# Start of the kernel: loading and mixing of the first conditioning-weight block, with the PE warm-up

A Trainium2 kernel in raw Bass, reviewed for correctness before it was run.

## The reference

~~~python
import numpy as np
import jax
import jax.numpy as jnp
def _softmax(x, axis=-1):
    return jax.nn.softmax(x, axis=axis)
def _gelu(x):
    return jax.nn.gelu(x, approximate=True)
def _silu(x):
    return jax.nn.silu(x)
def _sigmoid(x):
    return jax.nn.sigmoid(x)
def _layernorm(x, axis=-1, eps=1e-05):
    m = jnp.mean(x, axis=axis, keepdims=True)
    v = jnp.var(x, axis=axis, keepdims=True)
    return (x - m) / jnp.sqrt(v + eps)
def _scatter_add(tgt, idx, src, axis=0):
    return tgt.at[idx].add(src)
def _segment_sum(src, seg, n):
    return jax.ops.segment_sum(src, seg, n)
kernel_name = 'mk_adaln_ffn_d2_seqx_r4_cb9d26'
def setup_inputs(seed: int=0):
    np.random.seed(seed)
    _w = jnp.asarray
    def _rec_inputs():
        import jax
        import jax.numpy as jnp
        _rk = jax.random.key(seed)
        x = 7.22e-05 + 1 * jax.random.normal(jax.random.fold_in(_rk, 1), (4, 512, 256), jnp.float32)
        _lenS = 512 - jax.random.randint(jax.random.fold_in(_rk, 7), (4,), 0, max(1, 512 // 4) + 1, jnp.int32)
        _lenS2 = 512 - jax.random.randint(jax.random.fold_in(_rk, 8), (4,), 0, max(1, 512 // 4) + 1, jnp.int32)
        cond_8 = jax.random.uniform(jax.random.fold_in(_rk, 11), (4, 8), jnp.float32, 0.0, 0.999837)
        return (x, cond_8)
    x, cond_8 = _rec_inputs()
    def _L0_cond_setup():
        import jax, jax.numpy as jnp
        import numpy as np
        key = jax.random.key(seed)
        k1, k2, k3, k4, k5 = jax.random.split(key, 5)
        B, N, T, O, G = (32, 64, 256, 256, 8)
        x = jax.random.normal(k1, (B, N, T), dtype=jnp.float32)
        y = jax.random.uniform(k2, (B, G), dtype=jnp.float32)
        weight = jax.random.normal(k3, (G, O, T), dtype=jnp.float32) * (1.0 / np.sqrt(T))
        mask = jax.random.uniform(k4, (O, T), dtype=jnp.float32)
        bias = jax.random.normal(k5, (O,), dtype=jnp.float32)
        return {'x': x, 'y': y, 'weight': weight, 'mask': mask, 'bias': bias}
    _L0_cond_all = _L0_cond_setup()
    _L0_cond_in = {k: v for k, v in _L0_cond_all.items() if k in ('weight', 'mask', 'bias')}
    del _L0_cond_all
    def _L0_ffn_setup():
        import jax, jax.numpy as jnp
        import numpy as np
        K_TOP = 2
        key = jax.random.key(seed)
        k1, k2, k3 = jax.random.split(key, 3)
        B, S, H, E = (4, 512, 256, 8)
        hidden_states = jax.random.normal(k1, (B, S, H), dtype=jnp.float32)
        router_w = jax.random.normal(k2, (E, H), dtype=jnp.float32) * 0.02
        expert_weights = jax.random.normal(k3, (E, H, H), dtype=jnp.float32) * 0.02
        return {'hidden_states': hidden_states, 'router_w': router_w, 'expert_weights': expert_weights}
    _L0_ffn_all = _L0_ffn_setup()
    _L0_ffn_in = {k: v for k, v in _L0_ffn_all.items() if k in ('router_w', 'expert_weights')}
    del _L0_ffn_all
    def _L1_cond_setup():
        import jax, jax.numpy as jnp
        import numpy as np
        R = 16
        ALPHA = 32.0
        SCALING = ALPHA / R
        key = jax.random.key(seed)
        ks = jax.random.split(key, 6)
        B, T, C, O, E = (16, 375, 256, 256, 8)
        x = jax.random.normal(ks[0], (B, T, C), dtype=jnp.float32)
        w = jax.random.uniform(ks[1], (B, E), dtype=jnp.float32)
        W_base = jax.random.normal(ks[2], (O, C), dtype=jnp.float32) * 0.02
        b_base = jax.random.normal(ks[3], (O,), dtype=jnp.float32) * 0.02
        As = jax.random.normal(ks[4], (E, R, C), dtype=jnp.float32) * 0.02
        Bs = jax.random.normal(ks[5], (E, O, R), dtype=jnp.float32) * 0.02
        return {'x': x, 'w': w, 'W_base': W_base, 'b_base': b_base, 'As': As, 'Bs': Bs}
    _L1_cond_all = _L1_cond_setup()
    _L1_cond_in = {k: v for k, v in _L1_cond_all.items() if k in ('W_base', 'b_base', 'As', 'Bs')}
    del _L1_cond_all
    def _L1_ffn_setup():
        import jax, jax.numpy as jnp
        import numpy as np
        B, L, D = (4, 512, 256)
        E, K, S = (8, 2, 2)
        F = 352
        SCALE = 1.0
        INIT = 0.02
        def _swiglu(x, wg, wu, wd):
            return jax.nn.silu(x @ wg) * (x @ wu) @ wd
        key = jax.random.key(seed)
        ks = jax.random.split(key, 8)
        return {'hidden_states': jax.random.normal(ks[0], (B, L, D), jnp.float32), 'gate_w': jax.random.normal(ks[1], (D, E), jnp.float32) * INIT, 'exp_gate': jax.random.normal(ks[2], (E, D, F), jnp.float32) * INIT, 'exp_up': jax.random.normal(ks[3], (E, D, F), jnp.float32) * INIT, 'exp_down': jax.random.normal(ks[4], (E, F, D), jnp.float32) * INIT, 'sh_gate': jax.random.normal(ks[5], (S, D, F), jnp.float32) * INIT, 'sh_up': jax.random.normal(ks[6], (S, D, F), jnp.float32) * INIT, 'sh_down': jax.random.normal(ks[7], (S, F, D), jnp.float32) * INIT}
    _L1_ffn_all = _L1_ffn_setup()
    _L1_ffn_in = {k: v for k, v in _L1_ffn_all.items() if k in ('gate_w', 'exp_gate', 'exp_up', 'exp_down', 'sh_gate', 'sh_up', 'sh_down')}
    del _L1_ffn_all
    return {'x': x, 'cond_8': cond_8, 'L0_cond_weight': _L0_cond_in['weight'], 'L0_cond_mask': _L0_cond_in['mask'], 'L0_cond_bias': _L0_cond_in['bias'], 'L0_ffn_router_w': _L0_ffn_in['router_w'], 'L0_ffn_expert_weights': _L0_ffn_in['expert_weights'], 'L1_cond_W_base': _L1_cond_in['W_base'], 'L1_cond_b_base': _L1_cond_in['b_base'], 'L1_cond_As': _L1_cond_in['As'], 'L1_cond_Bs': _L1_cond_in['Bs'], 'L1_ffn_gate_w': _L1_ffn_in['gate_w'], 'L1_ffn_exp_gate': _L1_ffn_in['exp_gate'], 'L1_ffn_exp_up': _L1_ffn_in['exp_up'], 'L1_ffn_exp_down': _L1_ffn_in['exp_down'], 'L1_ffn_sh_gate': _L1_ffn_in['sh_gate'], 'L1_ffn_sh_up': _L1_ffn_in['sh_up'], 'L1_ffn_sh_down': _L1_ffn_in['sh_down']}
def reference(x, cond_8, L0_cond_weight, L0_cond_mask, L0_cond_bias, L0_ffn_router_w, L0_ffn_expert_weights, L1_cond_W_base, L1_cond_b_base, L1_cond_As, L1_cond_Bs, L1_ffn_gate_w, L1_ffn_exp_gate, L1_ffn_exp_up, L1_ffn_exp_down, L1_ffn_sh_gate, L1_ffn_sh_up, L1_ffn_sh_down):
    import jax
    import jax.numpy as jnp
    def _L0_cond_ref(x, y, weight, mask, bias):
        import jax, jax.numpy as jnp
        import numpy as np
        masked_w = weight * mask[None, :, :]
        w_bot = jnp.einsum('bg,got->bot', y, masked_w)
        return jnp.einsum('bnt,bot->bno', x, w_bot) + bias
    def _L0_ffn_ref(hidden_states, router_w, expert_weights):
        import jax, jax.numpy as jnp
        import numpy as np
        K_TOP = 2
        B, S, H = hidden_states.shape
        x = hidden_states.reshape(-1, H)
        logits = x @ router_w.T
        probs = jax.nn.softmax(logits, axis=-1)
        topk_vals, topk_idx = jax.lax.top_k(probs, K_TOP)
        topk_w = topk_vals / (topk_vals.sum(-1, keepdims=True) + 1e-06)
        expert_out = jnp.einsum('nh,eho->eno', x, expert_weights)
        combined = jnp.take_along_axis(expert_out.transpose(1, 0, 2), topk_idx[:, :, None], axis=1)
        combined = combined.transpose(1, 0, 2)
        remap_bias = jnp.take_along_axis(probs, topk_idx, axis=1).T[:, :, None]
        weights = topk_w.T[:, :, None]
        out = ((combined + remap_bias) * weights).sum(axis=0)
        return out.reshape(B, S, H)
    def _L1_cond_ref(x, w, W_base, b_base, As, Bs):
        import jax, jax.numpy as jnp
        import numpy as np
        R = 16
        ALPHA = 32.0
        SCALING = ALPHA / R
        out = jnp.einsum('btc,oc->bto', x, W_base) + b_base
        h = jnp.einsum('btc,erc->bter', x, As)
        lora = jnp.einsum('bter,eor,be->bto', h, Bs, w)
        return out + lora * SCALING
    def _L1_ffn_ref(hidden_states, gate_w, exp_gate, exp_up, exp_down, sh_gate, sh_up, sh_down):
        import jax, jax.numpy as jnp
        import numpy as np
        B, L, D = (4, 512, 256)
        E, K, S = (8, 2, 2)
        F = 352
        SCALE = 1.0
        INIT = 0.02
        def _swiglu(x, wg, wu, wd):
            return jax.nn.silu(x @ wg) * (x @ wu) @ wd
        Bx, Lx, Dx = hidden_states.shape
        x = hidden_states.reshape(-1, Dx)
        T = x.shape[0]
        shared = jnp.zeros_like(x)
        for i in range(sh_gate.shape[0]):
            shared = shared + _swiglu(x, sh_gate[i], sh_up[i], sh_down[i])
        logits = x @ gate_w
        probs = jax.nn.softmax(logits.astype(jnp.float32), axis=-1)
        w, sel = jax.lax.top_k(probs, K)
        w = w / jnp.sum(w, axis=-1, keepdims=True)
        w = w.astype(hidden_states.dtype)
        Wte = jnp.zeros((T, exp_gate.shape[0]), hidden_states.dtype)
        Wte = Wte.at[jnp.arange(T)[:, None], sel].add(w)
        routed = jnp.zeros_like(x)
        for e in range(exp_gate.shape[0]):
            routed = routed + Wte[:, e:e + 1] * _swiglu(x, exp_gate[e], exp_up[e], exp_down[e])
        out = shared + SCALE * routed
        return out.reshape(Bx, Lx, Dx)
    x = x + _L0_ffn_ref(_L0_cond_ref(x, cond_8, L0_cond_weight, L0_cond_mask, L0_cond_bias), L0_ffn_router_w, L0_ffn_expert_weights)
    x = x + _L1_ffn_ref(_L1_cond_ref(x, cond_8, L1_cond_W_base, L1_cond_b_base, L1_cond_As, L1_cond_Bs), L1_ffn_gate_w, L1_ffn_exp_gate, L1_ffn_exp_up, L1_ffn_exp_down, L1_ffn_sh_gate, L1_ffn_sh_up, L1_ffn_sh_down)
    return x
_drawn_inputs = setup_inputs
def setup_inputs(seed=0):
    import zlib
    import numpy as np
    out = dict(_drawn_inputs(seed))
    spreads = {}
    factors = {}
    for name, (base, spread) in spreads.items():
        noise = np.random.default_rng([zlib.crc32(name.encode()), seed]).standard_normal(out[name].shape)
        drawn = base * np.exp(spread * noise) if base else spread * noise
        out[name] = jnp.asarray(drawn.astype(out[name].dtype))
    for name, factor in factors.items():
        out[name] = (out[name] * factor).astype(out[name].dtype)
    return out
~~~

## The kernel before

This version passed the check below.

Parts that the change does not touch are left out, as marked.

~~~python
from contextlib import ExitStack
import concourse.bass as bass
from concourse import mybir
ALU = mybir.AluOpType
ACT = mybir.ActivationFunctionType
AX = mybir.AxisListType
F32 = mybir.dt.float32
F16 = mybir.dt.float16
I32 = mybir.dt.int32
P = 128
HI, LO = 0, 1
PASSES = ((HI, HI), (LO, HI), (HI, LO))
SWB = 64.0
SH0 = SWB
SX = 8.0
SW = 64.0
SWC = 32.0
SH1 = SX * SWC
SA = 512.0
LORA_SCALE = 2.0
EPS_TOPK = 1e-6
FAR = 1e30
def build_program(nc, small, xT, x, wc, mask, w0, wbase, lora_a, lora_b, w1, out):
    B, _, KT, S = xT.shape
    D = KT * P
    N = B * S
    GH = wc.shape[0]
    TQ = wc.shape[3]
    Q = P // TQ
    E = 2 * w0.shape[0]
    NT = N // P
    TPB = S // P
    PAIRS = E // 2
    PW = 2 * D
    NP, _, PIECE = w1.shape
    FT = 3
    NEXP = E + 2
    FLAT = NP * PIECE
    WE = FLAT // NEXP
    F = (WE - FT * D) // (2 * KT)
    FS = [min(P, F - P * f) for f in range(FT)]
    SHARED = NEXP - E
    SHARES = 8
    K_TOP = 2
    HALF = P // 2
    TILES = ((N * K_TOP + E * (HALF - 1)) // HALF + 1) // 2
    FULL = (N * K_TOP // HALF - E) // 2
    OWNERS = FULL + 2 * (TILES - FULL)
    PAD = E
    MIXED = TILES - FULL
    CYCLE = TILES // (MIXED + 1)
    TURNS = MIXED - 1
    TWO = NT // 2
    SF = SHARED * F
    REST = SF % P
    ST = SF // P + 1
    SR = [P] * (ST - 1) + [REST]
    DOWN_PASSES = [((HI, HI), (LO, HI), (HI, LO))] * (ST - 1) + [((HI, HI), (HI, LO))]
    EARLY = 3 * ST - 2
    DOWN = {ST + 1: 0, EARLY - 1: 1, 3 * ST: 2}
    WARM = 8
    FILL = 4
    DIRECT = (0, 2)
    HALVED = (2, 3)
    SCALED = [n for n in range(K_TOP * B) if n not in DIRECT]
    FIRST_SUM = 2
    ROW = 2 * D
    DUMMY = 3 * P
    ENTRIES = K_TOP * NT
    token_store = nc.dram_tensor("token_store", (N, ROW), F16).ap()
    results = nc.dram_tensor("results", (DUMMY + K_TOP * N, D), F32).ap()
    with ExitStack() as ctx:
        def sb(name, shape, dt, where=ctx):
            return where.enter_context(nc.sbuf_tensor(name, shape, dt))
        def sem(name):
            return ctx.enter_context(nc.semaphore(name))
        def flat(ap):
            return ap.rearrange("p a b -> p (a b)")
        xrow = sb("xrow", [P, NT, ROW], F16)
        own_gu = xrow[:].rearrange("p t w -> p (t w)")[:, 0:2 * KT * 2 * F].rearrange("p (a w) -> p a w", a=2)
        own_dn = xrow[:].rearrange("p t w -> p (t w)")[:, 2 * KT * 2 * F:2 * WE].rearrange("p (a w) -> p a w", a=2)
        hs = sb("hs", [P, 2, KT, N], F16)
        x1 = sb("x1", [P, NT, D], F32)
        w1s = sb("w1s", [P, 2, FLAT], F16)
        wls = sb("wls", [P, B, 2, KT, D], F16)
        rs = sb("rs", [P, 2, KT, 2, E], F16)
        tiny = sb("tiny", [P, small.shape[1]], F32)
        ends = [0, GH * B, GH * B + 2 * KT, GH * B + 2 * KT + 2 * KT * E, small.shape[1]]
        ycol, b_in, rin, ercol = (tiny[:, a:b] for a, b in zip(ends, ends[1:]))
        b_in = b_in.rearrange("p (l k) -> p l k", l=2)
        rin = rin.rearrange("p (l k e) -> p l k e", l=2, k=KT)
        stack = sb("stack", [P, Q], F32)
        mix = sb("mix", [P, GH * B, Q], F32)
        er_sc = sb("er_sc", [P, B], F32)
        b_sc = sb("b_sc", [P, 2, KT], F32)
        ident = sb("ident", [P, P], F32)
        ident16 = sb("ident16", [P, P], F16)
        before = sb("before", [P, P], F16)
        ones16 = sb("ones16", [P, P], F16)
        lane16 = sb("lane16", [P, P], F16)
        tile16 = sb("tile16", [P, TILES], F16)
        order16 = sb("order16", [P, ENTRIES], F16)
        lane = sb("lane", [P, 1], F32)
        dummy = sb("spare", [P, TILES], F32)
        slot_hi = sb("slot_hi", [P, ENTRIES], F32)
        slot_lo = sb("slot_lo", [P, ENTRIES], F32)
        inv = sb("inv", [P, 2, TILES], F32)
# ... lines 108 to 134 left out
        exp_warm = sb("exp_warm", [1, 1], F32)
        warm = sb("warm", [P, 512], F16)
        xs = xrow[:].rearrange("p t (a k n) -> p t a k n", a=2, k=KT)
        l0 = ExitStack()
        w0s = sb("w0s", [P, 2, KT, E * D], F16, l0)
        first = ExitStack()
        mask_in = sb("mask_in", [P, KT * D], F32, first)
        wacc = sb("wacc", [P, B, KT * D], F32, first)
        first.close()
        second = ExitStack()
        piece = sb("piece", [P, 2, PIECE], F32, second)
# ... lines 146 to 163 left out
        hot_hi = wls[:].rearrange("p b a k d -> p (b a k d)")[:, 0:ENTRIES * 2 * TILES].rearrange(
            "p (n a i) -> p n a i", n=ENTRIES, a=2)
        wc_in = x1[:].rearrange("p a b -> p (a b)").rearrange("p (h k q w) -> p h k q w", h=GH, k=KT, q=TQ)
        w0_in = [w1s[:, hl, FLAT - (n + 1) * 2 * KT * PW:FLAT - n * 2 * KT * PW].bitcast(F32)
                 .rearrange("p (k w) -> p k w", k=KT) for hl in range(2) for n in range(2)]
# ... lines 169 to 172 left out
        YW = 2 * K_TOP * TPB * D
        yg = [yg0[:]] + [w1s[:, HI, FLAT - (n + 1) * YW:FLAT - n * YW].bitcast(F32)
                         .rearrange("p (k t d) -> p k t d", k=K_TOP, t=TPB) for n in range(B - 1)]
        bank = [ctx.enter_context(nc.psum_tensor(f"bank{i}", [P, 512], F32)) for i in range(8)]
        bank16 = [b[:].bitcast(F16) for b in bank]
        names = (
# ... lines 179 to 186 left out
            "s_mix",
            "s_mixed",
            "s_wacc",
            "s_wahi",
# ... lines 191 to 223 left out
            "s_wllo",
            "s_tr",
            "s_trhi",
            "s_trlo",
            "s_rt",
            "s_rows",
            "s_sel",
            "s_rank",
            "s_idx",
            "s_ranked",
            "s_even",
            "s_hot",
            "s_slots",
            "s_lanes",
            "s_inv",
            "s_taken",
            "s_rowid",
            "s_gu",
            "s_sil",
            "s_prod",
            "s_ahi",
            "s_alo",
            "s_dn",
            "s_acc",
            "s_own_gu",
            "s_own_dn",
            "s_ra",
            "s_rx",
            "s_rg",
            "s_ru",
            "s_rsil",
            "s_rprod",
            "s_rhi",
            "s_rlo",
            "s_rc",
            "s_rcx",
            "s_rd",
            "s_ry",
            "s_w1",
            "s_scaled",
            "s_cmb",
            "s_out",
        )
        sm = {n: sem(n) for n in names}
        s_wc = [sem(f"s_wc{c}") for c in range(GH * KT)]
        s_x1 = [sem(f"s_x1{c}") for c in range(2)]
        s_xin = [sem(f"s_xin{c}") for c in range(B)]
        s_w0in = [sem(f"s_w0in{c}") for c in range(PAIRS)]
        s_piece = [sem(f"s_piece{c}") for c in range(NP)]
        s_row = [sem(f"s_row{c}") for c in range(2)]
        s_put = [sem(f"s_put{c}") for c in range(2)]
        s_yg = [[sem(f"s_yg{c}{k}") for k in range(K_TOP)] for c in range(B)]
        PARTS = [slice(0, TPB), slice(TPB, 2 * TPB), slice(2 * TPB, NT)]
        LORA = {1: 0, 2: 1, 4: 2, 6: 3}
        ALL = slice(0, NT)
        block = ctx.enter_context(nc.Block())
        def w_gu(hl, k, g, f):
            full = SF - REST
            o = k * 2 * SF + (g * full + f * P if f < ST - 1 else 2 * full)
            return w1s[:, hl, o:o + (P if f < ST - 1 else 2 * REST)]
        def w_dn(hl, f):
            o = KT * 2 * SF + f * D
            return w1s[:, hl, o:o + D]
        def chunk(c, hl):
            return xs[:, c * TPB:(c + 1) * TPB, hl].rearrange("p t k n -> p k t n")
        def unit(i):
            return i // ST, (0, ST - 1, *range(1, ST - 1))[i % ST] if i // ST == 1 else i % ST
        def side(i):
            return i % 2
        def h_bank(i):
            return bank[(i + 4) % 6 if i < B * KT else 4 + i % 2]
        def lora_bank(b):
            return bank[7 if b < 2 else 4]
        def turned():
            return bank[6][:, 0:2 * D].rearrange("p (t k n) -> p t k n", t=2, k=KT)
        def known(i):
            return not isinstance(i, int) or 0 <= i < TILES
        def again(i):
            return not isinstance(i, int) or i >= 2
        def mixed(i):
            return i % CYCLE == 2 and i < MIXED * CYCLE
        def slot_tile(i):
            return FULL + i // CYCLE if mixed(i) else i - min((i + 1) // CYCLE, MIXED)
        def owner(i):
            return FULL + 2 * (i // CYCLE) if mixed(i) else slot_tile(i)
        def landed(i, par):
            return i * 8 + (16 - 8 * par)
        def run_tiles(eng, step, ahead):
            for s in range(-2, 3):
                step(s, s % 2)
            pairs = (TILES - 3 - ahead) // 2
            with eng.Fori(0, pairs) as j:
                step(j * 2 + 3, 1)
                step(j * 2 + 4, 0)
            for s in range(3 + 2 * pairs, TILES):
                step(s, s % 2)
        @block.sync
        def _(sp):
            sp.dma_start(tiny[:], small).then_inc(sm["s_small"], 16)
            for k in range(KT):
                for h in range(GH):
                    sp.dma_start(wc_in[:, h, k], wc[h, k]).then_inc(s_wc[h * KT + k], 16)
            sp.dma_start(mask_in[:], mask).then_inc(sm["s_mask"], 16)
            def load_x(c):
                sp.dma_start(x_in[c], xT[c]).then_inc(s_xin[c], 16)
            def load_w0(j):
                sp.dma_start(w0_in[j], w0[j]).then_inc(s_w0in[j], 16)
            load_x(0)
            load_x(1)
            load_w0(0)
            load_x(2)
            load_x(3)
            load_w0(1)
            sp.wait_ge(sm["s_mixed"], B)
            sp.dma_start(x1[:, 0:TPB], x[0]).then_inc(s_x1[0], 16)
            load_w0(2)
            load_w0(3)
            for c in range(1, B):
                sp.dma_start(x1[:, c * TPB:(c + 1) * TPB], x[c]).then_inc(s_x1[1], 16)
            sp.wait_ge(sm["s_h"], B * KT)
            sp.dma_start(la[:], lora_a).then_inc(sm["s_lw"], 16)
            sp.dma_start(lb[:], lora_b).then_inc(sm["s_lw"], 16)
            sp.dma_start(wb_in[:], wbase).then_inc(sm["s_lw"], 16)
            def keep(c):
                sp.wait_ge(sm["s_rows"], (c + 1) * TPB)
                sp.dma_start(token_store[c * S:(c + 1) * S, :].rearrange("(t p) w -> p t w", p=P),
                             xrow[:, c * TPB:(c + 1) * TPB]).then_inc(sm["s_tok"], 16)
            for i in range(NP):
                if i >= 2:
                    sp.wait_ge(sm["s_pclo"], i - 1)
                sp.dma_start(piece[:, i % 2], w1[i]).then_inc(s_piece[i], 16)
                if i in (8, 12):
                    keep(i // 4 - 2)
            keep(2)
            keep(3)
            sp.wait_ge(sm["s_idx"], 1)
            sp.wait_ge(sm["s_tok"], 16 * B)
            sp.wait_ge(sm["s_pclo"], NP)
            for n in range(MIXED):
                at = nc.values_load_multi_w_load_instructions(
                    te[0:1, FULL + 2 * n + 1:FULL + 2 * n + 2], engines=(nc.sync.engine,), min_val=SHARED * WE,
                    max_val=(NEXP - 1) * WE,
                    skip_runtime_bounds_check_because="the table's entries are clamped where it is made")[1][0]
                if n:
                    sp.wait_ge(sm["s_ru"], CYCLE * n - 1)
                sp.dma_start(own_gu, w1s[:, :, bass.ds(at, KT * 2 * F)]).then_inc(sm["s_own_gu"], 16)
                if n:
                    sp.wait_ge(sm["s_rd"], CYCLE * n - 1)
                else:
                    sp.wait_ge(sm["s_ra"], 3)
                sp.dma_start(own_dn, w1s[:, :, bass.ds(at + KT * 2 * F, FT * D)]).then_inc(sm["s_own_dn"], 16)
# ... lines 375 to 381 left out
            for c in range(B - 1):
                sp.wait_ge(sm["s_acc"], (c + 1) * TPB)
                sp.wait_ge(sm["s_cmb"], K_TOP * (c + 1))
                tiles = slice(c * TPB, (c + 1) * TPB)
                sp.dma_start(out[:, tiles], x1[:, tiles]).then_inc(sm["s_out"], 16)
            for t in range((B - 1) * TPB, NT):
# ... lines 388 to 391 left out
        def _(pool):
# ... lines 393 to 398 left out
            link(nc.gpsimd.affine_select(out=ident[:], in_=ident[:], compare_op=ALU.not_equal, fill=1.0, base=0,
                                         pattern=[[-1, P]], channel_multiplier=1))
            nc.gpsimd.iota(lane16[:], [[1, P]], base=0, channel_multiplier=0, allow_small_or_imprecise_dtypes=True)
            nc.gpsimd.iota(tile16[:], [[1, TILES]], base=0, channel_multiplier=0,
                           allow_small_or_imprecise_dtypes=True)
            nc.gpsimd.iota(order16[:], [[1, ENTRIES]], base=DUMMY // P, channel_multiplier=0,
                           allow_small_or_imprecise_dtypes=True)
            nc.gpsimd.iota(lane[:], [[0, 1]], base=0, channel_multiplier=1, allow_small_or_imprecise_dtypes=True)
            nc.gpsimd.iota(dummy[:, 0:FULL], [[0, FULL // 2], [P, 2]], base=0, channel_multiplier=1,
                           allow_small_or_imprecise_dtypes=True)
            nc.gpsimd.iota(dummy[:, FULL:], [[0, MIXED]], base=2 * P, channel_multiplier=1,
                           allow_small_or_imprecise_dtypes=True)
            nc.gpsimd.iota(rank_e[:], [[-1, E]], base=E, channel_multiplier=0, allow_small_or_imprecise_dtypes=True)
            nc.gpsimd.iota(tile_no[:, 0:FULL], [[2, FULL], [0, 2 * E]], base=0, channel_multiplier=0,
                           allow_small_or_imprecise_dtypes=True)
            nc.gpsimd.iota(tile_no[:, FULL:], [[1, OWNERS - FULL], [0, 2 * E]], base=2 * FULL, channel_multiplier=0,
                           allow_small_or_imprecise_dtypes=True)
            nc.gpsimd.memset(scan[:], 0.0)
            nc.gpsimd.memset(sel16[:], 0.0)
# ... lines 418 to 422 left out
            for j in range(PAIRS):
                pool.wait_ge(sm["s_w0sc"], j + 1)
                for k in range(KT):
                    for n in range(PW // P):
                        at = slice(j * PW + n * P, j * PW + (n + 1) * P)
                        ins = nc.gpsimd.tensor_tensor(w0s[:, LO, k, at], w0_in[j][:, k, n * P:(n + 1) * P],
                                                      w0s[:, HI, k, at], ALU.subtract)
                ins.then_inc(sm["s_w0lo"], 1)
            for i in range(NP):
                pool.wait_ge(sm["s_pcsc"], i + 1)
                for n in range(SHARES):
                    part = slice(n * PIECE // SHARES, (n + 1) * PIECE // SHARES)
                    at = slice(i * PIECE + part.start, i * PIECE + part.stop)
                    ins = nc.gpsimd.tensor_tensor(w1s[:, LO, at], piece[:, i % 2, part], w1s[:, HI, at], ALU.subtract)
                ins.then_inc(sm["s_pclo"], 1)
            pool.wait_ge(sm["s_pclo"], NP)
# ... lines 439 to 461 left out
        def _(act):
# ... lines 463 to 532 left out
            for m in range(TWO):
# ... lines 534 to 562 left out
                split_piece(2 * m + 1)
            def scaled(o, part):
                c, k = SCALED[o] // K_TOP, SCALED[o] % K_TOP
                act.wait_ge(s_yg[c][k], 16)
# ... lines 567 to 570 left out
            def shared_act(i):
                (c, f), p = unit(i), side(i)
                M = SR[f]
# ... lines 574 to 626 left out
        def _(dve):
# ... lines 628 to 639 left out
            def masked(b):
                dve.wait_ge(sm["s_mixed"], b + 1)
                nc.vector.scalar_tensor_tensor(wacc[:, b], bank[b][:], SWB, mask_in[:], ALU.mult,
                                               ALU.mult).then_inc(sm["s_wacc"], 1)
            nc.vector.memset(warm[:], 0.0).then_inc(sm["s_warm"], 1)
            dve.wait_ge(sm["s_pool"], 2)
            link(nc.vector.tensor_reduce(stack[:], ident[:].rearrange("p (q m) -> p m q", m=Q), AX.X, ALU.add))
# ... lines 647 to 685 left out
            def second(tiles):
                link(nc.vector.scalar_tensor_tensor(t2[:, tiles], oh1[:, tiles], -FAR, lg[:, tiles], ALU.mult, ALU.add))
                top(t2[:, tiles], M2, oh2, tiles)
                link(nc.vector.tensor_tensor(t1[:, tiles], oh1[:, tiles], oh2[:, tiles], ALU.add))
            def shares0(part, tiles):
                dve.wait_ge(sm["s_exp"], part + 1)
                nc.vector.tensor_reduce(SUM[:, tiles], ex[:, tiles], AX.X, ALU.add)
                link(nc.vector.tensor_tensor(t1[:, tiles], ex[:, tiles], t1[:, tiles], ALU.mult))
# ... lines 694 to 699 left out
            def bias0(tiles):
# ... lines 701 to 703 left out
                nc.vector.scalar_tensor_tensor(BIAS[:, tiles], S2[:, tiles], SH0 * SW, SUM[:, tiles], ALU.mult,
                                               ALU.mult).then_inc(sm["s_r0"], 1)
            def take_logits(layer, part, tiles):
                dve.wait_ge(sm["s_log"], 5 if layer else part + 1)
                at = bank[6 + layer][:, 2 * tiles.start * E:2 * tiles.stop * E].rearrange("p (t a e) -> p t e a", a=2, e=E)
                nc.vector.tensor_reduce(lg[:, tiles], at, AX.X, ALU.add).then_inc(sm["s_lg"], 1)
                dve.wait_ge(sm["s_lg"], 3 * layer + part + 1)
            dve.wait_ge(sm["s_const"], 1)
            take_logits(0, 0, PARTS[0])
# ... lines 713 to 841 left out
            def hot_lanes(k):
                dve.wait_ge(sm["s_pclo"], NP)
                for n in range(k * ENTRIES // 8, (k + 1) * ENTRIES // 8):
                    nc.vector.tensor_scalar(hot_lo[:, n], lane16[:], slot_lo[:, n:n + 1], None, ALU.is_equal)
            def hot_tiles(step, part=0):
                n = slice(part * NT, (part + 1) * NT)
                shape = [P, NT, TILES]
# ... lines 849 to 872 left out
            def tile_experts(step):
# ... lines 874 to 892 left out
                nc.vector.tensor_copy(te8[:, :, 1, 2:4], full[:, 1:TURNS + 1, 0:2]).then_inc(sm["s_idx"], 1)
            def combine(n, part=range(TPB)):
                c, k = n // K_TOP, n % K_TOP
                if c < B - 1:
# ... lines 897 to 899 left out
                if n in DIRECT:
                    dve.wait_ge(sm["s_w1"], 1)
                    dve.wait_ge(s_yg[c][k], 16)
                    for q in part:
                        t = c * TPB + q
                        ins = nc.vector.scalar_tensor_tensor(x1[:, t], yg[c][:, k, q], (W1, W2)[k][:, t:t + 1],
                                                             x1[:, t], ALU.mult, ALU.add)
                else:
                    dve.wait_ge(sm["s_scaled"], SCALED.index(n) * TPB + part[-1] + 1)
                    tiles = slice(c * TPB + part[0], c * TPB + part[-1] + 1)
                    ins = nc.vector.tensor_tensor(x1[:, tiles], x1[:, tiles], yg[c][:, k, part[0]:part[-1] + 1], ALU.add)
                if part[-1] == TPB - 1:
                    ins.then_inc(sm["s_cmb"], 1)
            def shared_dve(i, between=None):
                (c, f), p = unit(i), side(i)
                M = SR[f]
                up = bank[2 * p + 1][0:M] if f < ST - 1 else bank[2 * p][0:M]
                dve.wait_ge(sm["s_sil"], i + 1)
                if i >= 2:
# ... lines 919 to 926 left out
                dve.wait_ge(sm["s_ahi"], i + 1)
                low = acts[:, c % 2, f, LO] if f < ST - 1 else acts[REST:2 * REST, c % 2, f, HI]
                nc.vector.tensor_tensor(low, prod[0:M, p], acts[0:M, c % 2, f, HI],
                                        ALU.subtract).then_inc(sm["s_alo"], 1)
# ... lines 931 to 935 left out
            def accumulate(c):
                if c == B - 1:
                    dve.wait_ge(sm["s_cmb"], B * K_TOP)
                for q in range(TPB):
                    t = c * TPB + q
                    if c == 0 and q < 2:
                        hot_lanes(2 * q)
                        hot_lanes(2 * q + 1)
                    if c == 1 and q == TPB - 2:
                        first_rows()
                    dve.wait_ge(sm["s_dn"], t + 1)
                    nc.vector.scalar_tensor_tensor(x1[:, t], bank[4 + q][:, 0:D], 1.0 / (SA * SW), x1[:, t],
                                                   ALU.mult, ALU.add).then_inc(sm["s_acc"], 1)
                    if c == 1:
                        for n in ((0,), (), (1,), (2, 3))[q]:
                            shares1(n)
                    if c == 2 and q == 1:
                        combine(0, range(TPB // 2))
                    if c == 2 and q == 2:
                        combine(0, range(TPB // 2, TPB))
            tr_lo(TWO - 1)
# ... lines 957 to 976 left out
            def step(s, par):
# ... lines 978 to 987 left out
                i = s + 2
                if known(i) and again(i):
                    dve.wait_ge(sm["s_ra"], i + 1)
                    dve.wait_ge(sm["s_ru"], i - 1)
                    nc.vector.tensor_copy(rT[:, par].rearrange("p a k n -> p (a k n)").bitcast(F32),
                                          bank[4][:, 0:D]).then_inc(sm["s_rx"], 1)
                i = s + 1
                if known(i):
                    dve.wait_ge(sm["s_ru"], i + 1)
                    dve.wait_ge(sm["s_rsil"], i + 1)
                    nc.vector.scalar_tensor_tensor(prod[:, q, 0:F], bank[2 * q + 1][:, 0:F], SA / (SH1 * SW),
                                                   sil[:, q, 0:F], ALU.mult, ALU.mult).then_inc(sm["s_rprod"], 1)
                    dve.wait_ge(sm["s_rhi"], i + 1)
                    nc.vector.tensor_tensor(ract[:, q, LO], prod[:, q, 0:F], ract[:, q, HI],
                                            ALU.subtract).then_inc(sm["s_rlo"], 1)
            dve.wait_ge(sm["s_ahi"], EARLY)
            run_tiles(dve, step, 2)
            step(TILES, TILES % 2)
            for i in range(EARLY, B * ST):
                n = FIRST_SUM + i - 3 * ST - 1
                shared_dve(i, (lambda: combine(n, range(TPB // 2))) if i > 3 * ST else None)
                if i > 3 * ST:
                    combine(n, range(TPB // 2, TPB))
                if i in DOWN:
                    accumulate(DOWN[i])
                if i == 3 * ST:
                    combine(1)
            for n in range(FIRST_SUM + B * ST - 3 * ST - 1, B * K_TOP):
                combine(n)
            accumulate(B - 1)
        @block.tensor
        def _(pe):
            def group(out_ap, terms, s=None):
                for i, (l, r) in enumerate(terms):
                    mm = nc.tensor.matmul(out_ap, l, r, start=(i == 0), stop=(i == len(terms) - 1))
                if s is not None:
                    mm.then_inc(sm[s], 1)
                return mm
            def pair(outs, upper, lower, s):
                for i in range(len(upper)):
                    for out_ap, terms in zip(outs, (upper, lower)):
                        l, r = terms[i]
                        mm = nc.tensor.matmul(out_ap, l, r, start=(i == 0), stop=(i == len(terms) - 1))
                mm.then_inc(sm[s], 1)
            pe.wait_ge(sm["s_warm"], 1)
            for _ in range(WARM):
                nc.tensor.matmul(bank[0][:], warm[:, 0:P], warm[:], start=True, stop=True)
            for _ in range(FILL):
                nc.tensor.matmul(bank[0][:, 0:P], warm[:, 0:P], warm[:, 0:P], start=True, stop=True)
            pe.wait_ge(sm["s_mix"], 1)
            for k in range(KT):
                for h in range(GH):
                    pe.wait_ge(s_wc[h * KT + k], 16)
                    for b in range(B):
                        for q in range(TQ):
                            mm = nc.tensor.matmul(bank[b][q * Q:(q + 1) * Q, k * D:(k + 1) * D], mix[:, h * B + b],
                                                  wc_in[:, h, k, q], start=(h == 0), stop=(h == GH - 1))
                        if h == GH - 1 and k == KT - 1:
                            mm.then_inc(sm["s_mixed"], 1)
            def project0_16(c):
                for o in range(KT):
                    i = c * KT + o
                    if i >= 6:
                        pe.wait_ge(sm["s_hlo"], i - 5)
                    group(h_bank(i)[:], [(wacc16[c][:, a, k * D + o * P:k * D + (o + 1) * P], x16[c][:, b, k])
                                         for k in range(KT) for a, b in PASSES], "s_h")
            def project0(c):
                for o in range(KT):
                    i = c * KT + o
                    if i >= 6:
                        pe.wait_ge(sm["s_hlo"], i - 5)
                    group(h_bank(i)[:], [(wacc[:, c, k * D + o * P:k * D + (o + 1) * P], x_in[c][:, k])
                                         for k in range(KT)], "s_h")
            def project1(c):
                for o in range(KT):
                    i = B * KT + c * KT + o
                    pe.wait_ge(sm["s_hlo"], i - 1)
                    group(h_bank(i)[:].rearrange("p (t n) -> p t n", n=P),
                          [(wls[:, c, a, k, o * P:(o + 1) * P], xs[:, c * TPB:(c + 1) * TPB, b, k])
                           for k in range(KT) for a, b in PASSES], "s_h")
            def logits(layer, c):
                pe.wait_ge(sm["s_hlo"], (layer * B + c + 1) * KT)
                for t in range(c * TPB, (c + 1) * TPB):
                    mm = group(bank[6 + layer][:, 2 * t * E:2 * (t + 1) * E],
                               [(hs[:, a, k, t * P:(t + 1) * P], rs[:, layer, k].rearrange("p a e -> p (a e)"))
                                for k in range(KT) for a in (HI, LO)])
                if c % 2 == 1 or (layer == 0 and c == 0):
                    mm.then_inc(sm["s_log"], 1)
            for c in range(B):
                if c in HALVED:
                    pe.wait_ge(sm[f"s_xlo{c}"], 1)
                    pe.wait_ge(sm["s_walo"], HALVED.index(c) + 1)
                    project0_16(c)
                else:
                    pe.wait_ge(s_xin[c], 16)
                    pe.wait_ge(sm["s_wacc"], (1, 2)[c])
                    project0(c)
                if c == 1:
                    pe.wait_ge(sm["s_rsp"], 2)
                if c in (1, 2):
                    logits(0, c - 1)
            def lora(b):
                pe.wait_ge(sm["s_lbw"], b + 1)
                if b >= 1:
# ... lines 1092 to 1096 left out
                for k in range(KT):
                    mm = group(lora_bank(b)[:, k * D:(k + 1) * D],
                               [(las[:, x, k * P:(k + 1) * P], lbw[:, b % 2, y]) for x, y in PASSES])
                mm.then_inc(sm["s_lora"], 1)
            def transposes(m):
                pe.wait_ge(sm["s_comb"], (m + 1) * 2 * E)
                if m == 0:
                    pe.wait_ge(sm["s_bias"], 2)
                    pe.wait_ge(sm["s_lg"], 3)
                else:
                    pe.wait_ge(sm["s_trlo"], m)
                for a in range(2):
                    for k in range(KT):
                        o = (a * KT + k) * P
                        mm = nc.tensor.transpose(bank[6][:, o:o + P], x1[:, 2 * m + a, k * P:(k + 1) * P], ident[:])
                mm.then_inc(sm["s_tr"], 1)
            def token_rows(c, tiles):
                for t in range(c * TPB + tiles[0], c * TPB + tiles[1] + 1):
                    if t >= c * TPB + 2:
                        pe.wait_ge(sm["s_rows"], t - 1)
                    for a in range(2):
                        for k in range(KT):
                            o = (a * KT + k) * P
                            mm = nc.tensor.transpose(bank16[4 + t % 2][:, o:o + P], hs[:, a, k, t * P:(t + 1) * P],
                                                     ident16[:])
                    mm.then_inc(sm["s_rt"], 1)
            def layer1_input(c):
                pe.wait_ge(sm["s_trlo"], (c + 1) * TPB // 2)
# ... lines 1125 to 1129 left out
            for m in range(TWO):
                for j in range(PAIRS):
# ... lines 1132 to 1135 left out
                    for a in range(2):
# ... lines 1137 to 1140 left out
                        group(bank[n % 4][:], [(hs[:, x, k, t * P:(t + 1) * P], w0s[:, y, k, j * PW:(j + 1) * PW])
                                               for k in range(KT) for x, y in PASSES], "s_ffn")
                    if m in LORA and j == 0:
                        lora(LORA[m])
                    if m == 0 and j in (1, 2):
                        logits(0, 1 + j)
                    if j == 1 and m >= 1:
                        transposes(m - 1)
                    if m >= 3 and m % 2 == 1:
                        c = (m - 3) // 2
                        if j == 0:
# ... lines 1152 to 1158 left out
            def first_rows(i):
                pe.wait_ge(s_row[i % 2], landed(i, i % 2))
                pe.wait_ge(sm["s_prod"], EARLY - 1 + i)
                for a in range(2):
                    for k in range(KT):
                        o = (a * KT + k) * P
                        mm = nc.tensor.transpose(bank16[2 * i][:, o:o + P], rows[:, i % 2, o:o + P], ident16[:])
                mm.then_inc(sm["s_ra"], 1)
            def down(c, parts=(range(ST),)):
                for part in parts:
                    pe.wait_ge(sm["s_alo"], c * ST + part[-1] + 1)
                    for q in range(TPB):
                        if c == 1 and q == TPB - 2:
                            first_rows(0)
                            first_rows(1)
                        if part[0] == 0:
                            if c == 0:
                                pe.wait_ge(sm["s_rows"], NT)
                                if q == 2:
                                    pe.wait_ge(sm["s_ranked"], 1)
                            else:
                                pe.wait_ge(sm["s_acc"], (c - 1) * TPB + q + 1)
                                if q == TPB - 1:
# ... lines 1182 to 1187 left out
                        if part[-1] == ST - 1:
                            mm.then_inc(sm["s_dn"], 1)
            def gate_up(i, between=None):
                (c, f), p = unit(i), side(i)
# ... lines 1192 to 1197 left out
                for g in range(2 if f < ST - 1 else 1):
                    if g and between is not None:
                        transposes(between)
                    mm = group(bank[2 * p + g][0:P if f < ST - 1 else 2 * REST],
                               [(w_gu(a, k, g, f), hs[:, b, k, c * S:(c + 1) * S])
                                for k in range(KT) for a, b in PASSES])
                mm.then_inc(sm["s_gu"], 1)
            def ranks():
                pe.wait_ge(sm["s_sel"], 1)
# ... lines 1207 to 1211 left out
                for t in range(NT, 2 * NT):
                    mm = nc.tensor.matmul(bank[6][:, NT * E:NT * E + E], ones16[:], sel[:, t * E:(t + 1) * E],
                                          start=(t == NT), stop=(t == 2 * NT - 1))
                mm.then_inc(sm["s_rank"], 1)
            def inverse():
                pe.wait_ge(sm["s_hot"], 2)
                pe.wait_ge(sm["s_lanes"], 1)
                pe.wait_ge(sm["s_acc"], TPB)
                for n in range(ENTRIES):
                    mm = nc.tensor.matmul(bank[7][:, 0:2 * TILES], hot_lo[:, n],
                                          hot_hi[:, n].rearrange("p a i -> p (a i)"),
                                          start=(n == 0), stop=(n == ENTRIES - 1))
                mm.then_inc(sm["s_inv"], 1)
            def experts(ap):
                return nc.values_load_multi_w_load_instructions(
# ... lines 1227 to 1244 left out
            def turn_rows(i, par):
                pe.wait_ge(s_row[par], landed(i, par))
                for a in range(2):
                    for k in range(KT):
                        o = (a * KT + k) * P
                        mm = nc.tensor.transpose(bank16[4][:, o:o + P], rows[:, par, o:o + P], ident16[:])
                mm.then_inc(sm["s_ra"], 1)
            def step(s, par, down_at, gate_at, down_own=None, gate_own=None):
                q = 1 - par
# ... lines 1254 to 1276 left out
                if known(i):
                    pe.wait_ge(sm["s_rlo"], i + 1)
                    for f in range(FT):
                        for a in range(2):
                            o = (2 * f + a) * P
                            mm = nc.tensor.transpose(bank16[5][0:FS[f], o:o + P],
                                                     ract[:, par, a, f * P:f * P + FS[f]], ident16[:])
                    mm.then_inc(sm["s_rc"], 1)
                i = s + 2
                if known(i):
# ... lines 1287 to 1335 left out
def kernel(x, cond_8, L0_cond_weight, L0_cond_mask, L0_cond_bias, L0_ffn_router_w, L0_ffn_expert_weights,
# ... lines 1337 to 1342 left out
    N, KT = Bb * S, D // P
    E, R, _ = L1_cond_As.shape
    F = L1_ffn_exp_gate.shape[2]
    TQ = 4
# ... lines 1347 to 1389 left out
    aps = {n: nc.dram_tensor(n, a.shape, mybir.dt.from_np(a.dtype), kind="ExternalInput").ap()
           for n, a in ins.items()}
    out = nc.dram_tensor("out", (P, N // P, D), F32, kind="ExternalOutput").ap()
# ... lines 1393 to 1396 left out
~~~

## The change

The first conditioning-weight block is loaded in two halves along its `q` axis, so that the tensor engine can begin mixing as soon as the first half has landed. The first half signals a new semaphore `s_half`, and the second signals the block's old one, `s_wc[0]`. The tensor engine runs the first half of the `q` range for every batch, waits for the second half, and then runs the rest. Since real work starts earlier, the warm-up shrinks to seven wide matmuls and the narrow fillers go away.

~~~diff
--- before.py
+++ after.py
@@ -57,10 +57,9 @@
     SR = [P] * (ST - 1) + [REST]
     DOWN_PASSES = [((HI, HI), (LO, HI), (HI, LO))] * (ST - 1) + [((HI, HI), (HI, LO))]
     EARLY = 3 * ST - 2
     DOWN = {ST + 1: 0, EARLY - 1: 1, 3 * ST: 2}
-    WARM = 8
-    FILL = 4
+    WARM = 7
     DIRECT = (0, 2)
     HALVED = (2, 3)
     SCALED = [n for n in range(K_TOP * B) if n not in DIRECT]
     FIRST_SUM = 2
@@ -265,8 +264,9 @@
             "s_out",
         )
         sm = {n: sem(n) for n in names}
         s_wc = [sem(f"s_wc{c}") for c in range(GH * KT)]
+        s_half = sem("s_half")
         s_x1 = [sem(f"s_x1{c}") for c in range(2)]
         s_xin = [sem(f"s_xin{c}") for c in range(B)]
         s_w0in = [sem(f"s_w0in{c}") for c in range(PAIRS)]
         s_piece = [sem(f"s_piece{c}") for c in range(NP)]
@@ -319,11 +319,15 @@
                 step(s, s % 2)
         @block.sync
         def _(sp):
             sp.dma_start(tiny[:], small).then_inc(sm["s_small"], 16)
+            for q in range(0, TQ, TQ // 2):
+                part = slice(q, q + TQ // 2)
+                sp.dma_start(wc_in[:, 0, 0, part], wc[0, 0, :, part]).then_inc(s_half if q == 0 else s_wc[0], 16)
             for k in range(KT):
                 for h in range(GH):
-                    sp.dma_start(wc_in[:, h, k], wc[h, k]).then_inc(s_wc[h * KT + k], 16)
+                    if k or h:
+                        sp.dma_start(wc_in[:, h, k], wc[h, k]).then_inc(s_wc[h * KT + k], 16)
             sp.dma_start(mask_in[:], mask).then_inc(sm["s_mask"], 16)
             def load_x(c):
                 sp.dma_start(x_in[c], xT[c]).then_inc(s_xin[c], 16)
             def load_w0(j):
@@ -1031,20 +1035,23 @@
                 mm.then_inc(sm[s], 1)
             pe.wait_ge(sm["s_warm"], 1)
             for _ in range(WARM):
                 nc.tensor.matmul(bank[0][:], warm[:, 0:P], warm[:], start=True, stop=True)
-            for _ in range(FILL):
-                nc.tensor.matmul(bank[0][:, 0:P], warm[:, 0:P], warm[:, 0:P], start=True, stop=True)
             pe.wait_ge(sm["s_mix"], 1)
             for k in range(KT):
                 for h in range(GH):
-                    pe.wait_ge(s_wc[h * KT + k], 16)
-                    for b in range(B):
-                        for q in range(TQ):
-                            mm = nc.tensor.matmul(bank[b][q * Q:(q + 1) * Q, k * D:(k + 1) * D], mix[:, h * B + b],
-                                                  wc_in[:, h, k, q], start=(h == 0), stop=(h == GH - 1))
-                        if h == GH - 1 and k == KT - 1:
-                            mm.then_inc(sm["s_mixed"], 1)
+                    first = h == 0 and k == 0
+                    pe.wait_ge(s_half if first else s_wc[h * KT + k], 16)
+                    for part in (range(TQ // 2), range(TQ // 2, TQ)) if first else (range(TQ),):
+                        if first and part[0]:
+                            pe.wait_ge(s_wc[0], 16)
+                        for b in range(B):
+                            for q in part:
+                                mm = nc.tensor.matmul(bank[b][q * Q:(q + 1) * Q, k * D:(k + 1) * D],
+                                                      mix[:, h * B + b], wc_in[:, h, k, q], start=(h == 0),
+                                                      stop=(h == GH - 1))
+                            if h == GH - 1 and k == KT - 1:
+                                mm.then_inc(sm["s_mixed"], 1)
             def project0_16(c):
                 for o in range(KT):
                     i = c * KT + o
                     if i >= 6:
~~~

## The check

The check is the build for the chip, then a run in the instruction-level simulator with its race detector on. The run must end, and the outputs must be finite and agree with the reference within bounds. The ways it can end:

A. it passes
B. a data race: two accesses to the same memory (SBUF, PSUM or DRAM) that nothing orders, a PSUM bank conflict among them
C. a semaphore race: a wait that different increments can meet, or an increment or clear that is not ordered with a wait and can change what the wait sees
D. deadlock or hang: instructions wait on each other for ever, whether the build finds the cycle, the simulator stops, or the run times out
E. NaN or inf turns up in an output or on the way
F. wrong values: finite, but they differ from the reference by more than the check allows
G. a read of memory that was never written or still holds another tile's data, or an access out of bounds
H. the build refuses the kernel: no space, an operand or instruction that the hardware rules do not allow, or a check of the builder such as low-precision accumulation
I. the chip stops the program with an error

## The review, before the run

**Shapes.** `TQ = wc.shape[3]` is 4 and `Q` is 32. `x1` holds 16·256 = 4096 floats per partition, and the moving operand must fill `k * D:(k + 1) * D`, which is 256 columns. Hence `GH` = 2 and `wc` is `[2, 2, 128, 4, 256]`. In `wc_in[:, 0, 0, part]` against `wc[0, 0, :, part]`, both sides are `[128, 2, 256]` with the same order of axes. The slices are 0:2 and 2:4, so together they cover exactly what `wc[0, 0]` covered. The loop that follows skips only `k == 0 and h == 0`, so blocks (0,1), (1,0) and (1,1) still load once each.

**Semaphores of the loads.** `s_half` gets one DMA of 16 and is waited on at 16. `s_wc[0]` also gets one DMA of 16, now the second half only. No semaphore is shared by two DMAs in flight, so a partial count from one cannot satisfy a wait meant for the other. The Trainium skill's "DMA: Bandwidth & Descriptors" makes only the full count of 16 evidence that the data landed, and both waits ask for it.

**PE reads against DMA writes.** The first part reads `q` = 0, 1, which are columns 0–511 of `x1`, after `s_half`. `if first and part[0]:` is false for `range(0, 2)` and true for `range(2, 4)`. The wait on `s_wc[0]` therefore stands before any read of `q` = 2, 3 in columns 512–1023. The second DMA may still be writing while the first part runs, but the bytes are disjoint.

**Reuse of `x1`.** The row loads into `x1` follow `sp.wait_ge(sm["s_mixed"], B)`. The increment sits on the last `q` of `h == GH - 1 and k == KT - 1`. There `first` is false and there is one part, so it fires once per batch, four times in all. The PE has waited on `s_half` and all four `s_wc` before that point. Every old load and read is thus ordered ahead of the new writes.

**PSUM.** Each `q` writes its own 32-partition quadrant, `q * Q:(q + 1) * Q`, of bank `b`. The skill's "PSUM — Partial Sum Buffer" gives the region cleared by a starting matmul as the bank times the written quadrants. Moving `q` = 2, 3 behind all four batches therefore clears nothing that `q` = 0, 1 still needs. For each (b, q, k), `h = 0` still starts and `h = 1` still accumulates. The clear at `k = 1` comes after the `k = 0` group has finished, as before. The matmul count stays at 64: 8 + 8 + 3·16.

**Warm-up.** The dropped matmuls wrote only `bank[0]` from `warm`, and nothing reads that result. The first mixing matmul in each quadrant starts afresh. The DVE reads bank `b` only after `s_mixed` reaches `b + 1`. `s_warm` is still waited on at 1. The tensor function shown has no use of `FILL` left.

**Python scoping.** `first` also names an `ExitStack` in `build_program`. The assignment inside the tensor function makes a local and leaves the outer name alone; `first.close()` runs in the outer scope. `first_rows` is a separate name. The `for part in (…) if first else (range(TQ),)` line parses as a conditional between two tuples of ranges.

**Deadlock.** The SP queue issues both halves with no wait in front of them. `s_mix` is waited on before `s_half`, as it stood before `s_wc[0]` earlier, and nothing feeding it gains a dependency on the PE.

**Resources and numerics.** One semaphore is added to roughly 130, against the 256 on the core, of which some are reserved. Summation order per output element is unchanged, so values should not move.

**Least trusted place.** The omitted lines could hold another wait on `s_wc[0]` that assumes the whole block has landed. In the shown code only the PE reads `wc_in`, and its `s_half` wait comes first.

Chances: A 95%, B 1%, C 0.5%, D 1%, E 0.3%, F 0.7%, G 0.5%, H 0.8%, I 0.2%.

Forecast: A

## The result

The version passed the check.

## An earlier try

An earlier version of this change failed with a semaphore race:

~~~text
SemaphoreRace: PE (I-2332) waits for semaphore $187 s_wc0 >= 16, which can be met by SP (I-53) (incremented it to 16) and also by SP (I-54) (incremented it to 32): on hardware the wait may pass after either.
~~~

From that version to this one:

~~~diff
--- before.py
+++ after.py
@@ -259,18 +259,19 @@
             "s_rd",
             "s_ry",
             "s_w1",
             "s_scaled",
             "s_cmb",
             "s_out",
         )
         sm = {n: sem(n) for n in names}
         s_wc = [sem(f"s_wc{c}") for c in range(GH * KT)]
+        s_half = sem("s_half")
         s_x1 = [sem(f"s_x1{c}") for c in range(2)]
         s_xin = [sem(f"s_xin{c}") for c in range(B)]
         s_w0in = [sem(f"s_w0in{c}") for c in range(PAIRS)]
         s_piece = [sem(f"s_piece{c}") for c in range(NP)]
         s_row = [sem(f"s_row{c}") for c in range(2)]
         s_put = [sem(f"s_put{c}") for c in range(2)]
         s_yg = [[sem(f"s_yg{c}{k}") for k in range(K_TOP)] for c in range(B)]
         PARTS = [slice(0, TPB), slice(TPB, 2 * TPB), slice(2 * TPB, NT)]
         LORA = {1: 0, 2: 1, 4: 2, 6: 3}
@@ -315,19 +316,19 @@
                 step(j * 2 + 3, 1)
                 step(j * 2 + 4, 0)
             for s in range(3 + 2 * pairs, TILES):
                 step(s, s % 2)
         @block.sync
         def _(sp):
             sp.dma_start(tiny[:], small).then_inc(sm["s_small"], 16)
             for q in range(0, TQ, TQ // 2):
                 part = slice(q, q + TQ // 2)
-                sp.dma_start(wc_in[:, 0, 0, part], wc[0, 0, :, part]).then_inc(s_wc[0], 16)
+                sp.dma_start(wc_in[:, 0, 0, part], wc[0, 0, :, part]).then_inc(s_half if q == 0 else s_wc[0], 16)
             for k in range(KT):
                 for h in range(GH):
                     if k or h:
                         sp.dma_start(wc_in[:, h, k], wc[h, k]).then_inc(s_wc[h * KT + k], 16)
             sp.dma_start(mask_in[:], mask).then_inc(sm["s_mask"], 16)
             def load_x(c):
                 sp.dma_start(x_in[c], xT[c]).then_inc(s_xin[c], 16)
             def load_w0(j):
                 sp.dma_start(w0_in[j], w0[j]).then_inc(s_w0in[j], 16)
@@ -1033,22 +1034,22 @@
                         mm = nc.tensor.matmul(out_ap, l, r, start=(i == 0), stop=(i == len(terms) - 1))
                 mm.then_inc(sm[s], 1)
             pe.wait_ge(sm["s_warm"], 1)
             for _ in range(WARM):
                 nc.tensor.matmul(bank[0][:], warm[:, 0:P], warm[:], start=True, stop=True)
             pe.wait_ge(sm["s_mix"], 1)
             for k in range(KT):
                 for h in range(GH):
                     first = h == 0 and k == 0
-                    pe.wait_ge(s_wc[h * KT + k], 16)
+                    pe.wait_ge(s_half if first else s_wc[h * KT + k], 16)
                     for part in (range(TQ // 2), range(TQ // 2, TQ)) if first else (range(TQ),):
                         if first and part[0]:
-                            pe.wait_ge(s_wc[0], 32)
+                            pe.wait_ge(s_wc[0], 16)
                         for b in range(B):
                             for q in part:
                                 mm = nc.tensor.matmul(bank[b][q * Q:(q + 1) * Q, k * D:(k + 1) * D],
                                                       mix[:, h * B + b], wc_in[:, h, k, q], start=(h == 0),
                                                       stop=(h == GH - 1))
                             if h == GH - 1 and k == KT - 1:
                                 mm.then_inc(sm["s_mixed"], 1)
             def project0_16(c):
                 for o in range(KT):
~~~

## Which parts matter

Each of these was run through the same check:

- the change without its part at lines 323 to 325 (from `for k in range(KT):`) of the kernel before: deadlocked ("DeadlockException: Deadlock detected! / simulate(): machine quiescent with 64 timeline(s) still parked — deadlock: /   core 0 I-1274: parked on SemWait { wait: SyncWait { sync_type: semaphore, id: 109, ant_name: Some("s_mixed"), wait_mode: sem_ge_imm, wait_value: Some(1), wait_reg: None }, receive_overhead_ns: 7 }")
- the change without its part at lines 1040 to 1046 (from `pe.wait_ge(s_wc[h * KT + k], 16)`) of the kernel before: passed the check

## Why

**One semaphore per half.** Block (0,0) now arrives as two DMAs from the SP queue: `.then_inc(s_half if q == 0 else s_wc[0], 16)`. Each semaphore receives one increment of 16 and is waited on at 16, so each wait has exactly one producer. The earlier try decides this point. There both halves signalled `s_wc[0]`, with waits at 16 and 32, and the detector reported that the wait for 16 "can be met by SP (I-53) (incremented it to 16) and also by SP (I-54) (incremented it to 32)". The two versions differ only in these semaphores: the new `s_half`, the DMA's target, and the two PE waits. The numbers 16 and 32 looked like a sequence, but the total 16 did not say which half had landed.

**Reads against loads.** With `TQ` = 4 the two parts are `q` = 0, 1 and `q` = 2, 3. The PE waits for `s_half` before the first part. `if first and part[0]:` is true only for the second part, which starts at 2, and `pe.wait_ge(s_wc[0], 16)` then precedes it. While the first part runs, the second DMA may still be writing, but to other columns of `wc_in`.

**A producer for the new wait.** The run without the SP part deadlocked. Without that part the SP queue keeps its old single load on `s_wc[0]`, and nothing increments `s_half`. In PE code order the `s_half` wait stands before all mixing matmuls. The `s_mixed` increment comes later, on the last `q` at `h == GH - 1 and k == KT - 1`.

The report shows an instruction parked on `s_mixed` with wait value 1, and that increment is therefore never reached. A wait for 1 fits `dve.wait_ge(sm["s_mixed"], b + 1)` at `b` = 0. The message does not name the engine, and some lines are left out. This is a missing increment rather than a cycle.

**The PE part left out.** Here the PE waits only for `s_wc[0]` at 16 and then reads all four `q`, although the first half signals `s_half`, which nobody awaits in the code shown. That passed. So the check does not show that a whole-block read needs its own wait on the first half.

A possible ground is the Trainium skill's "DMA: Bandwidth & Descriptors". It says a semaphore increment lands only after every earlier write from that SDMA engine, and both halves have 128 partitions outermost, which gives 16 engines each. Whether the detector reasons this way is not shown.

The run does not make `s_half` needless in the final version, where the first part reads before any wait on `s_wc[0]`. Removing only the `s_half` wait there was not run.

**PSUM order.** Moving `q` = 2, 3 behind all four batches changes only the order across quadrants, since `Q` = 32 rows is one quadrant. For each quadrant `h` = 0 still starts and `h` = 1 still accumulates, and the `k` = 1 start comes after the `k` = 0 group has ended.

**Reuse of `x1`.** `s_mixed` still gets four increments, because the last block is never `first`. `sp.wait_ge(sm["s_mixed"], B)` therefore still stands between the mixing reads and the row loads into `x1`.

**Warm-up.** The dropped matmuls wrote only `bank[0]`, which the first mixing matmuls start afresh.

## On a chip

The pass leaves open whether the earlier start and the seven warm-up matmuls save any time on a chip; nothing shown times either version. That the data is in place on a chip rests on the code, where each half has its own semaphore and is waited on at the full 16.

## The review in hindsight

The forecast was right. The deciding step was "No semaphore is shared by two DMAs in flight, so a partial count from one cannot satisfy a wait meant for the other." That is exactly the property the earlier try lacked, and the detector rejected it for that reason.

The check that `if first and part[0]:` is true only for `range(2, 4)` closed the read of the second half. The check that `s_half` gets one DMA of 16 closed the missing-producer case, which the run without the SP part shows to be a deadlock.

The review did not ask whether the second half's completion might already cover the first half. The run without the PE part raises that question, but the verdict did not depend on it. No real flaw shows in the steps.

## What to carry to other kernels

When one load is split into pieces that are consumed separately, give each piece its own semaphore: with both pieces on a shared one and waits at 16 and 32, the wait at 16 was reported as a semaphore race. Check that the new signal and its wait arrive together, because a wait whose increment is missing parks everything downstream of it. Do not take a pass as proof that a wait is needed: reading the whole block with only the second half's wait passed as well. Nor does that pass license dropping a wait, because a later DMA that runs on fewer engines says nothing about the other engines of an earlier one.
